# A change to a kernel

A Trainium2 kernel in Tile for eight cores. Each change is traced through the code before it is run; then its result is given, and at the end why.

## The inputs

From the reference program:

~~~python
kernel_name = 'mk_early_fusion_d1_tok_img1024_r4_447c3b'
~~~

The reference program's inputs, by name, type and shape, before any split over the cores:

~~~text
x: bfloat16 [16, 512, 256, 4]
txt: bfloat16 [16, 128, 256]
L0_tok_weight: bfloat16 [256, 4]
L0_tok_weighted_sum: bfloat16 [256, 256]
L0_attn_ln_g: bfloat16 [256]
L0_attn_ln_b: bfloat16 [256]
L0_attn_Wq: bfloat16 [256, 256]
L0_attn_bq: bfloat16 [256]
L0_attn_Wk: bfloat16 [256, 256]
L0_attn_bk: bfloat16 [256]
L0_attn_Wv: bfloat16 [256, 256]
L0_attn_bv: bfloat16 [256]
L0_attn_Wo: bfloat16 [256, 256]
L0_attn_bo: bfloat16 [256]
L0_ffn_router_w: bfloat16 [8, 256]
L0_ffn_w1: bfloat16 [8, 256, 1024]
L0_ffn_b1: bfloat16 [8, 1024]
L0_ffn_w2: bfloat16 [8, 1024, 256]
L0_ffn_b2: bfloat16 [8, 256]
~~~

## The kernel

This version passes the check below.

~~~python
import numpy as np
import concourse.bass as bass
import concourse.tile as tile
from concourse import mybir
from concourse.replica_groups import get_dma_mask_from_physical, logical_to_physical_core_id
AF = mybir.ActivationFunctionType
ALU = mybir.AluOpType
AX = mybir.AxisListType
F32 = mybir.dt.float32
BF = mybir.dt.bfloat16
F16 = mybir.dt.float16
I32 = mybir.dt.int32
U32 = mybir.dt.uint32
PSUM = bass.MemoryType.PSUM
DRAM = bass.MemoryType.DRAM
ENG = mybir.EngineType
NC = 8
NG = 3
TILES = ((("t", 0), ("t", 1), ("x", 0), ("x", 1)), (("x", 2), ("x", 3), ("x", 4), ("x", 5)), (("x", 6), ("x", 7)))
TT = tuple(len(t) for t in TILES)
TM = max(TT)
NF = 2
FT = (((0, 0), (0, 1), (0, 2), (0, 3), (1, 0), (1, 1)), ((1, 2), (1, 3), (2, 0), (2, 1)))
FN = tuple(len(t) for t in FT)
R = 256
E = 8
EPS = 1e-5
CAP = 1920.0
MAGIC = float(0x5F3759DF)
def input_shard_spec():
    ax = ("core_a", "core_b", "hbm")
    return {"x": (None, ax, None, None), "txt": (None, ax, None)}
def _consts():
    p = np.arange(128)
    t, b = p // 16, p % 16
    cols = {}
    cols["negid"] = -np.eye(128)
    cols["lstr"] = p[:, None] < p[None, :]
    cols["ones"] = np.ones((128, 128))
    cols["sb"] = b[:, None] == b[None, :]
    cols["st"] = (b[:, None] == b[None, :]) & (t[:, None] < t[None, :])
    cols["ind"] = b[:, None] == np.arange(16)[None, :]
    lb = np.zeros((128, 128))
    lb[0:16] = np.arange(16)[:, None] < b[None, :]
    bt = np.zeros((128, 128))
    bt[0:16] = np.arange(16)[:, None] == b[None, :]
    cols["lb"] = lb
    cols["bt"] = bt
    cols["hm"] = p[:, None] // 16 == np.arange(8)[None, :]
    names, off, parts = {}, 0, []
    for k, v in cols.items():
        names[k] = (off, v.shape[1])
        off += v.shape[1]
        parts.append(v.astype(np.float32))
    packed = np.concatenate(parts, 1).astype(np.float32)
    cm = np.zeros((8, 16, 8), np.float32)
    for c in range(8):
        cm[c] = (np.arange(8) < c)[None, :]
    return names, packed, cm.reshape(8, 128)
def kernel(tc, ins, outs):
    nc = tc.nc
    out = outs[0]
    names, packed, cmt = _consts()
    d_packed = nc.inline_tensor(packed.astype(np.float16), name="c_packed")
    d_ident = nc.inline_tensor(np.eye(128, dtype=np.float16), name="c_ident")
    d_cm = nc.inline_tensor(cmt, name="c_cm")
    from contextlib import ExitStack
    with ExitStack() as st:
        W = st.enter_context(tc.tile_pool(name="w", bufs=1))
        WE = st.enter_context(tc.tile_pool(name="we", bufs=1))
        A = st.enter_context(tc.tile_pool(name="a", bufs=1))
        L = st.enter_context(tc.tile_pool(name="l", bufs=2))
        PT = st.enter_context(tc.tile_pool(name="pt", bufs=2, space=PSUM))
        PM = st.enter_context(tc.tile_pool(name="pm", bufs=3, space=PSUM))
        FM = st.enter_context(tc.tile_pool(name="fm", bufs=3, space=PSUM))
        DR = st.enter_context(tc.tile_pool(name="dr", bufs=1, space=DRAM))
        nc.scalar.preload_act_table_set("exp_and_others")
        ident = W.tile([128, 128], F16, name="ident")
        nc.scalar.dma_start(ident[:], d_ident[:, :])
        identb = W.tile([128, 128], BF, name="identb")
        nc.vector.tensor_copy(identb[:], ident[:])
        x = ins["x"]
        txt = ins["txt"]
        xt = {}
        def load_tile(g, j, eng):
            a = j % 2
            kind, n = TILES[g][j - a]
            t0 = 8 * n
            if kind == "x":
                t = L.tile([128, 1024], BF, name="xin", bufs=8)
                eng.dma_start(t[:], x[:, t0:t0 + 16, :, :].rearrange("b (t a) i d -> a t b (i d)", a=2)[a])
            else:
                t = L.tile([128, 256], BF, name="junk")
                eng.dma_start(t[:], txt[:, t0:t0 + 16, :].rearrange("b (t a) d -> a t b d", a=2)[a])
            xt[g, j] = t
        wsum = W.tile([128, 2, 256], BF, name="wsum")
        wtk = W.tile([128, 2, 4], BF, name="wtk")
        nc.sync.dma_start(wsum[:], ins["L0_tok_weighted_sum"][:, :].rearrange("(k p) i -> p k i", p=128))
        nc.scalar.dma_start(wtk[:], ins["L0_tok_weight"][:, :].rearrange("(k p) d -> p k d", p=128))
        for j in (2, 3, 0, 1):
            load_tile(0, j, nc.sync if j % 2 == 0 else nc.scalar)
        QBs = [[W.tile([128, 8, 128 * TM], F16, name=f"QB{i}{m}") for m in range(2)] for i in range(2)]
        def zero(eng, t, n):
            for f in range(0, n, 2 * 2304):
                eng.memset(t[:, f:min(n, f + 2 * 2304)].bitcast(F32), 0.0)
        zero(nc.gpsimd, QBs[0][1][:].rearrange("p a b -> p (a b)"), 4096)
        cst = W.tile([128, packed.shape[1]], F16, name="cst")
        nc.gpsimd.dma_start(cst[:], d_packed[:, :])
        cn = {k: cst[:, o:o + n] for k, (o, n) in names.items()}
        vec = W.tile([16, 128], BF, name="vec")
        for i, nm in enumerate(["ln_g", "ln_b", "bq", "bk", "bv"]):
            nc.gpsimd.dma_start(vec[2 * i:2 * i + 2, :], ins["L0_attn_" + nm][:].rearrange("(k f) -> k f", k=2))
        wqkvo = {}
        for i, nm in enumerate("qkvo"):
            t = L.tile([128, 2, 256], BF, name="ys", bufs=4)
            (nc.scalar if i % 2 == 0 else nc.sync).dma_start(t[:], ins["L0_attn_W" + nm][:, :].rearrange("(k p) e -> p k e", p=128))
            wqkvo[nm] = t
        for g in (1, 2):
            for j in range(TT[g]):
                load_tile(g, j, nc.sync)
        rw = W.tile([8, 256], BF, name="rw")
        nc.gpsimd.dma_start(rw[:], ins["L0_ffn_router_w"][:, :])
        bo = W.tile([1, 256], BF, name="bo")
        nc.gpsimd.dma_start(bo[:], ins["L0_attn_bo"][:].rearrange("(a f) -> a f", a=1))
        KMs = [W.tile([128, 2, 2, 1152], F16, name=f"KM{i}") for i in range(2)]
        V1 = [W.tile([128, TT[g], 16, 17], F16, name=f"V1{g}") for g in range(NG)]
        zero(nc.vector, KMs[0][:].rearrange("p a b c -> p (a b c)"), 4608)
        for g in range(NG):
            nc.gpsimd.memset(V1[g][:, :, :, 16:17], 1.0)
        zero(nc.gpsimd, KMs[1][:].rearrange("p a b c -> p (a b c)"), 4608)
        zero(nc.gpsimd, QBs[1][1][:].rearrange("p a b -> p (a b)"), 4096)
        sel = W.tile([128, TM, 256], F16, name="sel")
        nc.gpsimd.tensor_copy(sel[:], ident[:, 1:1 + TM].unsqueeze(2).to_broadcast([128, TM, 256]))
        cTs = [W.tile([128, 128], F16, name=f"cT{g}") for g in range(NG)]
        for t in cTs:
            nc.gpsimd.memset(t[:], 0.0)
        b12 = W.tile([128, 1280], BF, name="b12")
        nc.gpsimd.memset(b12[:].bitcast(F32), 0.0)
        nc.gpsimd.dma_start(b12[0:8, 0:1024], ins["L0_ffn_b1"][:, :])
        nc.gpsimd.dma_start(b12[0:8, 1024:1280], ins["L0_ffn_b2"][:, :])
        pid = nc.sync.partition_id()
        cmask = W.tile([16, 8], F32, name="cmask")
        nc.sync.dma_start(cmask[:], d_cm[bass.ds(pid, 1), :].rearrange("a (p f) -> (a p) f", p=16))
        wex = {}
        def load_w(e, w, gate=None):
            w1v = w[:, 0:2048].rearrange("p (k f) -> p k f", k=2)
            w2v = w[:, 2048:4096].rearrange("p (c d) -> p c d", c=8)
            if gate is not None:
                nc.vector.tensor_copy(w[:, 2047:2049], gate)
            nc.sync.dma_start(w1v, ins["L0_ffn_w1"][e, :, :].rearrange("(k p) f -> p k f", p=128))
            nc.sync.dma_start(w2v, ins["L0_ffn_w2"][e, :, :].rearrange("(c p) d -> p c d", p=128))
            wex[e] = (w1v, w2v)
        for e in range(2):
            load_w(e, WE.tile([128, 4096], BF, name=f"wx{e}"))
        islot = W.tile([128, E * R // 2], F16, name="islot")
        nc.gpsimd.iota(islot[:], pattern=[[1, E * R // 2]], base=0, channel_multiplier=0, allow_small_or_imprecise_dtypes=True)
        rev = W.tile([128, 8], F32, name="rev")
        nc.gpsimd.iota(rev[:], pattern=[[-1, 8]], base=8, channel_multiplier=0, allow_small_or_imprecise_dtypes=True)
        yTs = [W.tile([128, 2, R], BF, name=f"yT{i}") for i in range(2)]
        for t in yTs:
            nc.gpsimd.memset(t[:], 0.0)
        hm = W.tile([128, 8], F32, name="hm")
        w2a = L.tile([128, 2, 256, 4], F16, name="hT")
        for k in range(2):
            nc.vector.tensor_tensor(
                w2a[:, k, :, :], wsum[:, k, :].unsqueeze(2).to_broadcast([128, 256, 4]),
                wtk[:, k, :].unsqueeze(1).to_broadcast([128, 256, 4]), ALU.mult)
        w2t = L.tile([128, 8, 256], F16, name="hT")
        for k in range(2):
            pt = FM.tile([128, 8, 128], F16, name="fm")
            for c in range(8):
                nc.tensor.transpose(pt[:, c, :], w2a[:, k, :, :].rearrange("p i d -> p (i d)")[:, 128 * c:128 * c + 128], ident[:])
            nc.scalar.copy(w2t[:, :, 128 * k:128 * k + 128], pt[:])
        bias = W.tile([128, 3, 2], F32, name="bias")
        bq4 = W.tile([128, 2], F32, name="bq4")
        woh = W.tile([128, 2, 256], F16, name="woh")
        rwT = W.tile([128, 2, 8], F16, name="rwT")
        wf = {}
        def prep():
            nc.vector.tensor_copy(hm[:], cn["hm"])
            pt = FM.tile([128, 16], BF, name="fm")
            nc.tensor.transpose(pt[:, 0:10], vec[0:10, :], identb[0:10, 0:10])
            vT = W.tile([128, 16], F32, name="vT")
            nc.vector.tensor_copy(vT[:, 0:10], pt[:, 0:10])
            vTb = W.tile([128, 16], BF, name="vTb")
            nc.vector.tensor_copy(vTb[:, 0:10], pt[:, 0:10])
            for nm in "qkv":
                t = W.tile([128, 2, 256], F16, name="wf" + nm)
                for k in range(2):
                    nc.vector.tensor_scalar(out=t[:, k, :], in0=wqkvo[nm][:, k, :], scalar1=vT[:, k:k + 1], scalar2=None, op0=ALU.mult)
                wf[nm] = t
            pb = FM.tile([128, 8], F32, name="fm")
            for ni, nm in enumerate("qkv"):
                for m in range(2):
                    for k in range(2):
                        nc.tensor.matmul(pb[:, 2 * ni + m:2 * ni + m + 1], lhsT=wqkvo[nm][:, k, 128 * m:128 * m + 128],
                                         rhs=vTb[:, 2 + k:3 + k], start=(k == 0), stop=(k == 1))
            nc.vector.tensor_tensor(bias[:].rearrange("p a b -> p (a b)"), pb[:, 0:6], vT[:, 4:10], ALU.add)
            nc.vector.tensor_scalar(out=bq4[:], in0=bias[:, 0, :], scalar1=0.25, scalar2=None, op0=ALU.mult)
            bvh = W.tile([128, 2], F16, name="bvh")
            nc.vector.tensor_copy(bvh[:], bias[:, 2, :])
            nc.vector.tensor_copy(woh[:], wqkvo["o"][:])
            yield
            pbo = FM.tile([1, 256], F32, name="fm")
            for m in range(2):
                nc.tensor.matmul(pbo[:], lhsT=bvh[:, m:m + 1], rhs=woh[:, m, :], start=(m == 0), stop=(m == 1))
            bof = W.tile([1, 256], F16, name="bof")
            nc.vector.tensor_tensor(bof[:], pbo[:], bo[:], ALU.add)
            nc.gpsimd.tensor_copy(sel[0:1, :, :], bof[:].unsqueeze(1).to_broadcast([1, TM, 256]))
            pt = FM.tile([128, 2, 8], BF, name="fm")
            for k in range(2):
                nc.tensor.transpose(pt[:, k, :], rw[:, 128 * k:128 * k + 128], identb[0:8, 0:8])
            nc.vector.tensor_copy(rwT[:], pt[:])
            yield
        lgj = W.tile([128, sum(FN), 8], F32, name="lgj")
        cpj = W.tile([128, sum(FN)], F32, name="cpj")
        cntl = W.tile([16, NF, 2, 8], F32, name="cntl")
        nc.gpsimd.memset(cntl[:], 0.0)
        yd = [DR.tile([E * R, 256], BF, name=f"yd{g}") for g in range(NF)]
        rb2 = W.tile([128, 4096], BF, name="rb2")
        rbuf = {}
        st_g = [dict() for _ in range(NG)]
        st_f = [dict() for _ in range(NF)]
        X3 = [A.tile([128, FN[f], 256], BF, name=f"x3b{f}") for f in range(NF)]
        PLG = [A.tile([128, FN[f], 8], F32, name=f"plg{f}") for f in range(NF)]
        def fkind(f, i):
            c, j = FT[f][i]
            return TILES[c][j]
        def rsqrt(eng, y, v, n):
            t = L.tile([128, n], F32, name=f"nt{n}")
            eng.tensor_scalar(out=y.bitcast(I32), in0=v.bitcast(I32), scalar1=-0.5, scalar2=MAGIC, op0=ALU.mult, op1=ALU.add)
            for _ in range(2):
                if eng is nc.vector:
                    eng.scalar_tensor_tensor(out=t[:], in0=y, scalar=-0.5, in1=y, op0=ALU.mult, op1=ALU.mult)
                    eng.tensor_tensor(t[:], t[:], v, ALU.mult)
                    eng.scalar_tensor_tensor(out=y, in0=t[:], scalar=1.5, in1=y, op0=ALU.add, op1=ALU.mult)
                else:
                    eng.tensor_tensor(t[:], y, y, ALU.mult)
                    eng.tensor_tensor(t[:], t[:], v, ALU.mult)
                    eng.tensor_scalar(out=t[:], in0=t[:], scalar1=-0.5, scalar2=1.5, op0=ALU.mult, op1=ALU.add)
                    eng.tensor_tensor(y, y, t[:], ALU.mult)
        def chain(g):
            S = st_g[g]
            T = TT[g]
            NP = T // 2
            N = 128 * T
            def mmt(shape, dt):
                return FM.tile(shape, dt, name="fm") if S.get("alt") else PM.tile(shape, dt, name="mm")
            def trt(shape, dt):
                return FM.tile(shape, dt, name="fm") if S.get("alt") else PT.tile(shape, dt, name="tr")
            h = A.tile([128, T, 256], F16, name=f"h{g}")
            stt = A.tile([128, T, 6], F32, name=f"st{g}")
            mv = A.tile([128, T, 2], F32, name=f"mv{g}")
            for j in range(T):
                if TILES[g][j][0] == "t":
                    nc.vector.tensor_copy(h[:, j, :], xt[g, j][:])
                    nc.vector.bn_stats(stt[:, j, :], xt[g, j][:])
                else:
                    pt = trt([128, 8, 128], BF)
                    for c in range(8):
                        nc.tensor.transpose(pt[:, c, :], xt[g, j][:, 128 * c:128 * c + 128], identb[:])
                    xT = L.tile([128, 8, 128], BF, name="xT")
                    if j % 2 == 0 and g == 0:
                        nc.vector.tensor_copy(xT[:], pt[:])
                    else:
                        nc.scalar.copy(xT[:], pt[:])
                    ph = mmt([128, 256], F32)
                    for c in range(8):
                        nc.tensor.matmul(ph[:], lhsT=xT[:, c, :], rhs=w2t[:, c, :], start=(c == 0), stop=(c == 7))
                    nc.vector.bn_stats(stt[:, j, :], ph[:])
                    nc.scalar.copy(h[:, j, :], ph[:])
                nc.vector.bn_aggr(mv[:, j, :], stt[:, j, :])
                yield "tok"
            ve = A.tile([128, 2, T], F32, name=f"ve{g}")
            eng = nc.vector if g == 0 else nc.gpsimd
            eng.tensor_scalar(out=ve[:, 1, :], in0=mv[:, :, 1], scalar1=1.0 + EPS, scalar2=EPS * EPS, op0=ALU.mult, op1=ALU.add)
            eng.tensor_scalar(out=ve[:, 0, :], in0=mv[:, :, 1], scalar1=EPS, scalar2=None, op0=ALU.add)
            rr = A.tile([128, 2, T], F32, name=f"rr{g}")
            rsqrt(eng, rr[:].rearrange("p a b -> p (a b)"), ve[:].rearrange("p a b -> p (a b)"), 2 * T)
            yield "ln1"
            zT = A.tile([128, 2, N], F16, name=f"zT{g % 2}")
            for pr_ in range(NP):
                z = L.tile([128, 2, 256], F16, name="z")
                for u in range(2):
                    i = 2 * pr_ + u
                    nc.vector.tensor_scalar(out=z[:, u, :], in0=h[:, i, :], scalar1=mv[:, i, 0:1], scalar2=rr[:, 1, i:i + 1], op0=ALU.subtract, op1=ALU.mult)
                pt = trt([128, 2, 256], F16)
                for u in range(2):
                    for k in range(2):
                        nc.tensor.transpose(pt[:, k, 128 * u:128 * u + 128], z[:, u, 128 * k:128 * k + 128], ident[:])
                if pr_ == 0:
                    nc.vector.tensor_copy(zT[:, :, 256 * pr_:256 * pr_ + 256], pt[:])
                else:
                    nc.scalar.copy(zT[:, :, 256 * pr_:256 * pr_ + 256], pt[:])
                yield "z"
            qT = A.tile([128, 2, N], F16, name=f"qT{g % 2}")
            QB = [QBs[g % 2][m][:, :, 0:N] for m in range(2)]
            S["QB"] = QB
            for m in (1, 0):
                for c0 in range(0, N, 512):
                    cw = min(512, N - c0)
                    pi = mmt([128, cw], F32)
                    for k in range(2):
                        nc.tensor.matmul(pi[:], lhsT=wf["q"][:, k, 128 * m:128 * m + 128], rhs=zT[:, k, c0:c0 + cw], start=(k == 0), stop=(k == 1))
                    nc.scalar.activation(qT[:, m, c0:c0 + cw], pi[:], AF.Identity, scale=0.25, bias=bq4[:, m:m + 1])
                for hh in range(8):
                    if m == 0 and g < 2:
                        nc.vector.tensor_scalar(out=QB[0][:, hh, :], in0=qT[:, m, :], scalar1=hm[:, hh:hh + 1], scalar2=None, op0=ALU.mult)
                    else:
                        nc.sync.dma_start(QB[m][16 * hh:16 * hh + 16, hh, :], qT[16 * hh:16 * hh + 16, m, :])
                yield "q"
            cc6 = L.tile([128, 8], F16, name="cc6")
            nc.gpsimd.memset(cc6[:], 1.0)
            nc.vector.scalar_tensor_tensor(out=cc6[:, 1:1 + T], in0=mv[:, :, 0], scalar=-1.0, in1=rr[:, 0, :], op0=ALU.mult, op1=ALU.mult)
            r1p = A.tile([128, T], F32, name=f"r1p{g}")
            nc.vector.tensor_scalar(out=r1p[:], in0=rr[:, 0, :], scalar1=1.0, scalar2=None, op0=ALU.add)
            sm2 = A.tile([128, 2, T], F32, name=f"sm2{g}")
            mn2 = A.tile([128, T], F32, name=f"mn2{g}")
            def keys(p_):
                KM = KMs[p_ % 2]
                for m in range(2):
                    pk = mmt([128, 256], F32)
                    for k in range(2):
                        nc.tensor.matmul(pk[:], lhsT=wf["k"][:, k, 128 * m:128 * m + 128], rhs=zT[:, k, 256 * p_:256 * p_ + 256], start=(k == 0), stop=(k == 1))
                    dg = KM[:, m, :, :].rearrange("p a (j c) -> p a j c", c=144)[:, :, :, 0:16]
                    src = pk[:].rearrange("p (a j b) -> p a j b", a=2, j=8)
                    nc.scalar.activation(dg, src, AF.Identity, bias=bias[:, 1, m:m + 1])
            def vals(p_):
                pv = mmt([128, 2, 256], F32)
                for u in range(2):
                    a = 2 * p_ + u
                    for k in range(2):
                        nc.tensor.matmul(pv[:, u, :], lhsT=zT[:, k, 128 * a:128 * a + 128], rhs=wf["v"][:, k, :], start=(k == 0), stop=(k == 1))
                nc.scalar.copy(V1[g][:, 2 * p_:2 * p_ + 2, :, 0:16], pv[:].rearrange("p u (h d) -> p u h d", h=16))
            keys(0)
            yield "k"
            r2 = A.tile([128, T], F32, name=f"r2{g}")
            def pair(p_):
                sl = slice(2 * p_, 2 * p_ + 2)
                KM = KMs[p_ % 2]
                ps = mmt([128, 2, 2, 128], F32)
                for u in range(2):
                    a = 2 * p_ + u
                    for m in range(2):
                        for j in range(8):
                            nc.tensor.matmul(ps[:, u, m, :].rearrange("p (h s) -> p h s", h=8), lhsT=KM[:, m, u, 128 * j:128 * j + 128],
                                             rhs=QB[m][:, :, 128 * a + 16 * j:128 * a + 16 * j + 16], start=(j == 0 and m == 0 and u == 0), stop=(j == 7), skip_group_check=True)
                sc = L.tile([128, 4, 128], F16, name="sc")
                nc.scalar.copy(sc[:], ps[:].rearrange("p u m c -> p (u m) c"))
                if p_ + 1 < NP:
                    keys(p_ + 1)
                yield "s1"
                pt = trt([128, 4, 128], F16)
                for um in range(4):
                    nc.tensor.transpose(pt[:, um, :], sc[:, um, :], ident[:])
                vals(p_)
                mx = L.tile([128, 4, 8], F16, name="mx")
                nc.vector.tensor_reduce(mx[:], pt[:].rearrange("p m (t q) -> p m t q", t=8), axis=AX.X, op=ALU.max)
                mxb = L.tile([128, 4, 8, 16], F16, name="mxb")
                nc.vector.tensor_copy(mxb[:], mx[:].unsqueeze(3).to_broadcast([128, 4, 8, 16]))
                yield "s2a"
                for um in range(4):
                    nc.tensor.matmul(ps[:, um // 2, um % 2, :], lhsT=mxb[:, um, :, :].rearrange("p t q -> p (t q)"), rhs=cn["negid"], start=False, stop=True, skip_group_check=True)
                Ex = L.tile([128, 2, 16, 16], F16, name="Ex")
                nc.scalar.activation(Ex[:], ps[:].rearrange("p u m (h s) -> p u (m h) s", h=8), AF.Exp)
                EB = L.tile([128, 2, 16, 128], F16, name="EB")
                for t in range(8):
                    if t < 6:
                        nc.vector.tensor_scalar(out=EB[:, :, :, 16 * t:16 * t + 16], in0=Ex[:], scalar1=hm[:, t:t + 1], scalar2=None, op0=ALU.mult)
                    else:
                        nc.scalar.activation(EB[:, :, :, 16 * t:16 * t + 16], Ex[:], AF.Copy, scale=hm[:, t:t + 1])
                if p_ == 0:
                    pt = trt([8, 128], F16)
                    nc.tensor.transpose(pt[:], cc6[:], ident[:])
                    nc.vector.tensor_copy(cTs[g][0:8, :], pt[:])
                yield "s2b"
                on = L.tile([128, 2, 16, 16], F16, name="on")
                for u in range(2):
                    a = 2 * p_ + u
                    po = mmt([128, 16, 17], F32)
                    for hh in range(16):
                        nc.tensor.matmul(po[:, hh, :], lhsT=EB[:, u, hh, :], rhs=V1[g][:, a, hh, :], start=True, stop=True)
                    rc = L.tile([128, 16], F32, name="rc")
                    nc.vector.reciprocal(rc[:], po[:, :, 16])
                    nc.vector.tensor_tensor(on[:, u], po[:, :, 0:16], rc[:].unsqueeze(2).to_broadcast([128, 16, 16]), ALU.mult)
                yield "o1"
                pt = trt([128, 2, 2, 128], F16)
                for u in range(2):
                    for m in range(2):
                        nc.tensor.transpose(pt[:, u, m, :], on[:, u].rearrange("p h d -> p (h d)")[:, 128 * m:128 * m + 128], ident[:])
                oT = L.tile([128, 2, 2, 128], F16, name="oT")
                nc.scalar.copy(oT[:], pt[:])
                yield "o2a"
                pw = mmt([128, 2, 256], F32)
                for u in range(2):
                    a = 2 * p_ + u
                    nc.tensor.matmul(pw[:, u, :], lhsT=cTs[g][:], rhs=sel[:, a, :], start=True, stop=False)
                    for m in range(2):
                        nc.tensor.matmul(pw[:, u, :], lhsT=oT[:, u, m, :], rhs=woh[:, m, :], start=False, stop=(m == 1))
                for u in range(2):
                    a = 2 * p_ + u
                    nc.vector.scalar_tensor_tensor(out=h[:, a, :], in0=h[:, a, :], scalar=r1p[:, a:a + 1], in1=pw[:, u, :], op0=ALU.mult, op1=ALU.add, accum_out=sm2[:, 0, a:a + 1])
                for u in range(2):
                    a = 2 * p_ + u
                    junk = L.tile([128, 256], BF, name="junk")
                    nc.scalar.activation(junk[:], h[:, a, :], AF.Square, accum_out=sm2[:, 1, a:a + 1])
                yield "o2b"
                ve2 = L.tile([128, 2], F32, name="ve2")
                eng = nc.gpsimd if g == 0 else nc.vector
                eng.tensor_scalar(out=mn2[:, sl], in0=sm2[:, 0, sl], scalar1=1.0 / 256, scalar2=None, op0=ALU.mult)
                eng.tensor_scalar(out=ve2[:], in0=sm2[:, 1, sl], scalar1=1.0 / 256, scalar2=EPS, op0=ALU.mult, op1=ALU.add)
                msq = L.tile([128, 2], F32, name="msq")
                eng.tensor_tensor(msq[:], mn2[:, sl], mn2[:, sl], ALU.mult)
                eng.tensor_tensor(ve2[:], ve2[:], msq[:], ALU.subtract)
                rsqrt(eng, r2[:, sl], ve2[:], 2)
                yield "x0"
                x3 = L.tile([128, 2, 256], F16, name="x3")
                for u in range(2):
                    i = 2 * p_ + u
                    nc.vector.tensor_scalar(out=x3[:, u, :], in0=h[:, i, :], scalar1=mn2[:, i:i + 1], scalar2=r2[:, i:i + 1], op0=ALU.subtract, op1=ALU.mult)
                f, i0 = next((f, FT[f].index((g, 2 * p_))) for f in range(NF) if (g, 2 * p_) in FT[f])
                nc.gpsimd.tensor_copy(X3[f][:, i0:i0 + 2, :], x3[:])
                yield "x1a"
                pt = trt([128, 2, 2, 128], F16)
                for u in range(2):
                    for k in range(2):
                        nc.tensor.transpose(pt[:, u, k, :], x3[:, u, 128 * k:128 * k + 128], ident[:])
                x3T = L.tile([128, 2, 2, 128], F16, name="x3T")
                nc.scalar.copy(x3T[:], pt[:])
                yield "x1b"
                pl = mmt([128, 2, 8], F32)
                for u in range(2):
                    for k in range(2):
                        nc.tensor.matmul(pl[:, u, :], lhsT=x3T[:, u, k, :], rhs=rwT[:, k, :], start=(k == 0), stop=(k == 1))
                nc.vector.tensor_copy(PLG[f][:, i0:i0 + 2, :], pl[:])
                yield "x1c"
            S["pair"] = pair
            S["h"] = h
            yield "ready"
        def route(g):
            S = st_f[g]
            T = FN[g]
            plg = PLG[g]
            def mmt(shape, dt):
                return PM.tile(shape, dt, name="mm")
            revb = rev[:].unsqueeze(1).to_broadcast([128, T, 8])
            mxl = L.tile([128, T], F32, name=f"mxl{g}")
            nc.vector.tensor_reduce(mxl[:], plg[:], axis=AX.X, op=ALU.max)
            mxlb = mxl[:].unsqueeze(2).to_broadcast([128, T, 8])
            oh = L.tile([128, T, 8], F32, name=f"oh0{g}")
            nc.vector.tensor_tensor(oh[:], plg[:], mxlb, ALU.is_equal)
            nc.vector.tensor_tensor(oh[:], oh[:], revb, ALU.mult)
            am = L.tile([128, T], F32, name=f"am{g}")
            nc.vector.tensor_reduce(am[:], oh[:], axis=AX.X, op=ALU.max)
            ohb = A.tile([128, T, 8], F16, name=f"ohb{g}")
            nc.vector.tensor_tensor(ohb[:], revb, am[:].unsqueeze(2).to_broadcast([128, T, 8]), ALU.is_equal)
            lg = lgj[:, sum(FN[:g]):sum(FN[:g + 1]), :]
            nc.vector.tensor_tensor(lg, plg[:], mxlb, ALU.subtract)
            pr = mmt([128, T + 1, 8], F32)
            nc.tensor.matmul(pr[:, 0:T, :], lhsT=cn["lstr"], rhs=ohb[:], start=True, stop=False, skip_group_check=True)
            for sh in range(1, T + 1):
                nc.tensor.matmul(pr[:, sh:T + 1, :], lhsT=cn["ones"], rhs=ohb[:, 0:T + 1 - sh, :], start=False, stop=(sh == T), skip_group_check=True)
            ne = A.tile([128, 8], I32, name=f"ne{g}")
            nc.vector.tensor_scalar(out=ne[:], in0=pr[:, T, :], scalar1=1.0, scalar2=float(R), op0=ALU.max, op1=ALU.min)
            es = L.tile([128, T], F32, name=f"es{g}")
            nc.vector.tensor_scalar(out=es[:], in0=am[:], scalar1=-float(R), scalar2=8.0 * R, op0=ALU.mult, op1=ALU.add)
            rk8 = L.tile([128, T, 8], F32, name=f"rk8{g}")
            rk = L.tile([128, T], F32, name=f"rk{g}")
            nc.vector.tensor_tensor(rk8[:], pr[:, 0:T, :], ohb[:], ALU.mult)
            nc.vector.tensor_reduce(rk[:], rk8[:], axis=AX.X, op=ALU.add)
            sid2 = A.tile([128, 2, T], F32, name=f"sid2{g}")
            nc.vector.tensor_scalar(out=sid2[:, 0, :], in0=rk[:], scalar1=float(R) - 0.5, scalar2=8192.0, op0=ALU.is_ge, op1=ALU.mult)
            nc.vector.tensor_tensor(rk[:], es[:], rk[:], ALU.add)
            nc.vector.tensor_tensor(sid2[:, 0, :], sid2[:, 0, :], rk[:], ALU.add)
            nc.vector.tensor_scalar(out=sid2[:, 1, :], in0=sid2[:, 0, :], scalar1=-4.0 * R, scalar2=None, op0=ALU.add)
            sidu = A.tile([128, T], U32, name=f"sidu{g}")
            nc.vector.tensor_copy(sidu[:], sid2[:, 0, :])
            S["ne"], S["sid2"], S["sidu"], S["ohb"], S["lg"] = ne, sid2, sidu, ohb, lg
            pc = mmt([16, 2, 8], F32)
            for sg, kind in enumerate("xt"):
                js = [j for j in range(T) if fkind(g, j)[0] == kind]
                for j in js:
                    nc.tensor.matmul(pc[:, sg, :], lhsT=cn["ind"], rhs=ohb[:, j, :], start=(j == js[0]), stop=(j == js[-1]))
                if js:
                    nc.vector.tensor_copy(cntl[:, g, sg, :], pc[:, sg, :])
        def chosen(g0, g1):
            t0, t1 = sum(FN[:g0]), sum(FN[:g1])
            lg = lgj[:, t0:t1, :]
            nc.scalar.activation(lg, lg, AF.Tanh, scale=0.5)
            dn = L.tile([128, t1 - t0, 8], F32, name=f"dn{t0}")
            nc.vector.tensor_scalar(out=dn[:], in0=lg, scalar1=-1.0, scalar2=1.0, op0=ALU.mult, op1=ALU.add)
            nc.vector.reciprocal(dn[:], dn[:])
            nc.vector.scalar_tensor_tensor(out=lg, in0=lg, scalar=1.0, in1=dn[:], op0=ALU.add, op1=ALU.mult)
            cp = cpj[:, t0:t1]
            nc.vector.tensor_reduce(cp, lg, axis=AX.X, op=ALU.add)
            nc.vector.reciprocal(cp, cp)
            for g in range(g0, g1):
                st_f[g]["cp"] = cpj[:, sum(FN[:g]):sum(FN[:g + 1])]
        wide = []
        def ffn(g, order):
            S = st_f[g]
            T = FN[g]
            ne = S["ne"]
            x3 = X3[g]
            Pc = {}
            def build_p(hf):
                for i in range(T):
                    P = L.tile([128, 4, R], BF, name="xin", bufs=8)
                    nc.vector.tensor_scalar(out=P[:].rearrange("p e r -> p (e r)"), in0=islot[:], scalar1=S["sid2"][:, hf, i:i + 1], scalar2=None, op0=ALU.is_equal)
                    Pc[hf, i] = P
            def dispatch(n):
                e = order[n]
                if n == 2:
                    build_p(1)
                rv = nc.tensor.value_load(ne[0:1, e:e + 1])
                sr = nc.tensor.shape_register(e)
                nc.tensor.move_shape([sr], [[(1, rv)]])
                ra = nc.scalar.value_load(ne[0:1, e:e + 1])
                sa = nc.scalar.shape_register(e)
                nc.scalar.move_shape([sa], [[(1, ra), (R, 2)]])
                sb = nc.tensor.shape_register(8 + e)
                nc.tensor.move_shape([sb], [[(0, rv)]])
                px = FM.tile([128, 2, R], F32, name="fm") if not wide else PM.tile([128, 2, R], F32, name="mm")
                for k in range(2):
                    for i in range(T):
                        nc.tensor.matmul(px[:, k, :].shape_from_register(sr), lhsT=x3[:, i, 128 * k:128 * k + 128],
                                         rhs=Pc[e // 4, i][:, e % 4, :].shape_from_register(sr), start=(i == 0), stop=(i == T - 1))
                xs = L.tile([128, 2, R], BF, name="xs")
                nc.scalar.activation(xs[:].shape_from_register(sa), px[:].shape_from_register(sa), AF.Copy)
                return e, xs, sr, sb, sa
            def flush(e, yT):
                pt = FM.tile([128, 2, 256], BF, name="fm") if not wide else PT.tile([128, 2, 256], BF, name="tr")
                for s in range(2):
                    for k in range(2):
                        nc.tensor.transpose(pt[:, s, 128 * k:128 * k + 128], yT[:, k, 128 * s:128 * s + 128], identb[:])
                ys = L.tile([128, 2, 256], BF, name="ys", bufs=4)
                nc.scalar.copy(ys[:], pt[:])
                nc.sync.dma_start(yd[g][R * e:R * e + R, :].rearrange("(s p) d -> p s d", p=128), ys[:])
            def mm1(e, xs, sr, sb, sa, hT, h4):
                w1t = wex[e][0]
                for q in (2 * h4, 2 * h4 + 1):
                    ph = FM.tile([128, 2, R], F32, name="fm")
                    for cc in range(2):
                        c = 2 * q + cc
                        o = ph[:, cc, :].shape_from_register(sr)
                        nc.tensor.matmul(o, lhsT=b12[:, 128 * c:128 * c + 128], rhs=identb[:, e:e + 1].to_broadcast([128, R]).shape_from_register(sb), start=True, stop=False)
                        for k in range(2):
                            nc.tensor.matmul(o, lhsT=w1t[:, k, 128 * c:128 * c + 128], rhs=xs[:, k, :].shape_from_register(sr), start=False, stop=(k == 1))
                    nc.scalar.activation(hT[:, 2 * q:2 * q + 2, :].shape_from_register(sa), ph[:].shape_from_register(sa), AF.Gelu)
            def mm2(n, e, sr, sb, sa, hT):
                w2e = wex[e][1]
                py = FM.tile([128, 2, R], F32, name="fm") if not wide else PM.tile([128, 2, R], F32, name="mm")
                for k in range(2):
                    o = py[:, k, :].shape_from_register(sr)
                    nc.tensor.matmul(o, lhsT=b12[:, 1024 + 128 * k:1152 + 128 * k], rhs=identb[:, e:e + 1].to_broadcast([128, R]).shape_from_register(sb), start=True, stop=False)
                    for c in range(8):
                        nc.tensor.matmul(o, lhsT=w2e[:, c, 128 * k:128 * k + 128], rhs=hT[:, c, :].shape_from_register(sr), start=False, stop=(c == 7))
                yT = yTs[n % 2]
                nc.scalar.activation(yT[:].shape_from_register(sa), py[:].shape_from_register(sa), AF.Copy)
                return (e, yT)
            build_p(0)
            yield
            cur = dispatch(0)
            yield
            prev = None
            for n in range(8):
                e, xs, sr, sb, sa = cur
                hT = L.tile([128, 8, R], BF, name="hT")
                mm1(e, xs, sr, sb, sa, hT, 0)
                if prev is not None:
                    pend = mm2(*prev)
                mm1(e, xs, sr, sb, sa, hT, 1)
                yield
                if n < 7:
                    cur = dispatch(n + 1)
                if prev is not None:
                    flush(*pend)
                prev = (n, e, sr, sb, sa, hT)
                yield
            flush(*mm2(*prev))
            yg = A.tile([128, T, 256], BF, name=f"x3b{g}")
            for i in range(T):
                nc.gpsimd.indirect_dma_start(out=yg[:, i, :], out_offset=None, in_=yd[g][:, :],
                                             in_offset=bass.IndirectOffsetOnAxis(ap=S["sidu"][:, i:i + 1], axis=0))
            S["yg"] = yg
        cnta = W.tile([16, NC, 16 * NF], F32, name="cnta")
        allb = W.tile([128, 8], F16, name="allb")
        nc.gpsimd.memset(allb[:], 0.0)
        base = W.tile([128, NF, 2, 8], F16, name="base")
        nc.gpsimd.memset(base[:], 0.0)
        def exchange():
            with tc.collective(replica_groups=[list(range(8))], shared_outs=[cnta[:]], sems=1) as cc:
                (rv,) = cc.sems
                inc = cc.remote_dma_broadcast_einops(cnta[:], cntl[:].rearrange("p a b e -> p (a b e)"), remote_sem=rv, repeat="R p f -> S p R f")
                cc.wait_inc(rv, inc, acquire=[cnta[:]])
            tot = W.tile([16, 2, 8, NC], F32, name="tot")
            v = cnta[:].rearrange("p c (g s e) -> p g s e c", g=NF, s=2)
            nc.vector.tensor_tensor(tot[:], v[:, 0], v[:, 1], ALU.add)
            for g in range(2, NF):
                nc.vector.tensor_tensor(tot[:], tot[:], v[:, g], ALU.add)
            sm = W.tile([16, 2, 8], F32, name="sm")
            nc.vector.tensor_reduce(sm[:], tot[:], axis=AX.X, op=ALU.add)
            nc.vector.tensor_tensor(allb[0:16, :], sm[:, 0, :], sm[:, 1, :], ALU.add)
            nc.vector.tensor_tensor(tot[:].rearrange("p s e c -> p (s e) c"), tot[:].rearrange("p s e c -> p (s e) c"),
                                    cmask[:].unsqueeze(1).to_broadcast([16, 16, 8]), ALU.mult)
            pre = W.tile([16, 2, 8], F32, name="pre")
            nc.vector.tensor_reduce(pre[:], tot[:], axis=AX.X, op=ALU.add)
            nc.vector.tensor_tensor(pre[:, 1, :], pre[:, 1, :], sm[:, 0, :], ALU.add)
            nc.vector.tensor_copy(base[0:16, 0, :, :], pre[:])
            for g in range(1, NF):
                nc.vector.tensor_tensor(base[0:16, g, :, :], base[0:16, g - 1, :, :], cntl[:, g - 1, :, :], ALU.add)
            for g in range(NF):
                S = st_f[g]
                T = FN[g]
                ohb = S["ohb"]
                pq = PM.tile([128, T, 8], F32, name="mm")
                nc.tensor.matmul(pq[:], lhsT=cn["st"], rhs=ohb[:], start=True, stop=False, skip_group_check=True)
                for kind in "xt":
                    js = [j for j in range(T) if fkind(g, j)[0] == kind]
                    if js:
                        for i0 in js[::2]:
                            nc.tensor.matmul(pq[:, i0, :], lhsT=cn["st"], rhs=ohb[:, i0 + 1, :], start=False, stop=False, skip_group_check=True)
                            nc.tensor.matmul(pq[:, i0 + 1, :], lhsT=cn["st"], rhs=ohb[:, i0, :], start=False, stop=False, skip_group_check=True)
                            nc.tensor.matmul(pq[:, i0 + 1, :], lhsT=ident[:], rhs=ohb[:, i0, :], start=False, stop=False, skip_group_check=True)
                            for i2 in range(js[0], i0):
                                for i in (i0, i0 + 1):
                                    nc.tensor.matmul(pq[:, i, :], lhsT=cn["sb"], rhs=ohb[:, i2, :], start=False, stop=False, skip_group_check=True)
                for i in range(T):
                    sg = 0 if fkind(g, i)[0] == "x" else 1
                    nc.tensor.matmul(pq[:, i, :], lhsT=cn["lb"], rhs=allb[:], start=False, stop=False, skip_group_check=True)
                    nc.tensor.matmul(pq[:, i, :], lhsT=cn["bt"], rhs=base[:, g, sg, :], start=False, stop=True, skip_group_check=True)
                q8 = L.tile([128, T, 8], F32, name=f"q8{g}")
                nc.vector.tensor_tensor(q8[:], pq[:], ohb[:], ALU.mult)
                gt = A.tile([128, T], F32, name=f"gt{g}")
                nc.vector.tensor_reduce(gt[:], q8[:], axis=AX.X, op=ALU.add)
                nc.vector.tensor_scalar(out=gt[:], in0=gt[:], scalar1=CAP - 0.5, scalar2=None, op0=ALU.is_lt)
                S["gt"] = gt
        def combine(g):
            S = st_f[g]
            nc.vector.tensor_tensor(S["gt"][:], S["gt"][:], S["cp"], ALU.mult)
            for i in range(FN[g]):
                nc.vector.scalar_tensor_tensor(out=S["yg"][:, i, :], in0=S["yg"][:, i, :], scalar=S["gt"][:, i:i + 1], in1=st_g[FT[g][i][0]]["h"][:, FT[g][i][1], :], op0=ALU.mult, op1=ALU.add)
        def send(cc, g):
            fin = st_f[g]["yg"]
            rv = cc.sems[sum(FN[:g]) // 2:sum(FN[:g + 1]) // 2]
            for arm in tc.SwitchCoreId([ENG.Pool], n=128):
                r = arm.logical % 8
                dst = logical_to_physical_core_id(arm.logical - r)
                mask = get_dma_mask_from_physical(arm.pa.phys, dst)
                pa = type(arm.pa).from_phys(dst, node_id=arm.node_id_4)
                for p_ in range(FN[g] // 2):
                    cc.remote_dma(rbuf[g][p_][:, r, :, :], fin[:, 2 * p_:2 * p_ + 2, :], remote_sem=rv[p_],
                                  pid=pa.pnc, routing_id=pa.rid, dma_engine_mask=mask)
                if r == 0:
                    n = 0
                    for q in range(8):
                        src = logical_to_physical_core_id(arm.logical + q)
                        n += bin(get_dma_mask_from_physical(src, arm.pa.phys)).count("1")
                    for p_ in range(FN[g] // 2):
                        cc.wait_inc(rv[p_], n, acquire=[rbuf[g][p_]])
        def store(g, engs, ps):
            qs = [{ENG.SP: nc.sync, ENG.Activation: nc.scalar, ENG.Pool: nc.gpsimd}[e] for e in engs]
            for arm in tc.SwitchCoreId(engs, n=128):
                if arm.logical % 8 == 0:
                    for p_ in ps:
                        kind, n0 = fkind(g, 2 * p_)
                        for r in range(8):
                            p0 = 64 * r + 8 * n0 if kind == "x" else 512 + 16 * r + 8 * n0
                            eng = qs[r % len(engs)]
                            eng.dma_start(out[:, p0:p0 + 16, :].rearrange("b (t a) d -> t b (a d)", a=2), rbuf[g][p_][:, r, :, :].rearrange("p a d -> p (a d)"))
        def go(it, n=99):
            for _ in range(n):
                if next(it, StopIteration) is StopIteration:
                    return
        def until(it, *tags):
            while True:
                t = next(it, None)
                if t is None or t in tags:
                    return
        ch = [chain(g) for g in range(NG)]
        pp_ = prep()
        for g in range(1, NG):
            st_g[g]["alt"] = True
        go(ch[0], 4)
        go(pp_, 1)
        go(ch[0], 1)
        go(ch[0], 2)
        go(ch[1], 1)
        go(ch[0], 2)
        go(pp_)
        go(ch[0], 2)
        go(ch[1], 3)
        hooks = {0: [(1, 3)], 1: [(1, 2), (2, 1)], 2: [(1, 2), (2, 2)], 3: [(2, 2)], 4: [(2, 1)], 5: [(2, 2)]}
        starts = [0, 1, 3, 4, 6]
        pairs = [(0, 0), (0, 1), (1, 0), (1, 1), (2, 0)]
        live = {}
        first = 13
        fr = None
        for rd in range(0, 16):
            if rd == 1:
                for e in range(2, 4):
                    load_w(e, WE.tile([128, 4096], BF, name=f"wx{e}"), st_g[0]["QB"][1][:, 0, 0:2])
            if rd == first:
                for g in range(1, NG):
                    st_g[g]["alt"] = False
                chosen(0, 1)
                fr = ffn(0, [0, 1, 2, 3, 4, 5, 6, 7])
                go(fr, 1)
            for i, (g, p) in enumerate(pairs):
                k = rd - starts[i]
                if k == 0:
                    live[i] = st_g[g]["pair"](p)
                if 0 <= k < 10:
                    go(live[i], 1)
                if k == 9 and i in (2, 4):
                    route(0 if i == 2 else 1)
            for (g, n) in hooks.get(rd, ()):
                go(ch[g], n)
            if fr is not None:
                go(fr, 2)
            if rd in (5, 7):
                for m in range(2):
                    load_w(4 + m + rd - 5, QBs[1 if rd == 5 else 0][m][:].rearrange("p a b -> p (a b)").bitcast(BF))
        wide.append(1)
        exchange()
        f1 = ffn(1, [0, 1, 2, 3, 4, 5, 6, 7])
        go(fr, 15)
        go(f1, 1)
        go(fr)
        v4 = lambda t: t.rearrange("p (r a d) -> p r a d", r=8, a=2)
        bufs = [v4(KMs[i][:].rearrange("p a b c -> p (a b c)")[:, 0:4096].bitcast(BF)) for i in range(2)]
        bufs += [v4(L.tile([128, 4096], BF, name="EB")[:]) for i in range(2)] + [v4(rb2[:])]
        rbuf[0], rbuf[1] = bufs[0:3], bufs[3:5]
        with tc.collective(replica_groups=[list(range(8))], shared_outs=bufs, sems=sum(FN) // 2) as cc:
            with tc.manual_schedule(engines={ENG.SP, ENG.DVE}):
                go(f1, 5)
                chosen(1, 2)
                go(f1, 2)
                combine(0)
                send(cc, 0)
                store(0, [ENG.Pool], [0])
                go(f1)
                store(0, [ENG.SP], [1, 2])
                combine(1)
                send(cc, 1)
                store(1, [ENG.SP, ENG.Activation, ENG.Pool], [0, 1])
~~~

## The check

Each version is built for the chip and then run in the instruction-level simulator with its race detector on. The run must end, and the outputs must be finite and agree with the reference within bounds. A version can fail by a data race, a semaphore race, a deadlock, NaN or inf, wrong values, a read of memory that it has not written, or a refusal by the build. The simulator fills memory that was never written with NaN and refuses most reads of bytes that still belong to an earlier tile. Tile gives a tile its slot at its first write; tiles of one tag take their slots in the order in which the code first writes them, while other ready work may be reordered; a deadlock over slots is found when the kernel is built.

## Change 1, to the kernel above

~~~diff
--- before.py
+++ after.py
@@ -23,6 +23,7 @@
 FT = (((0, 0), (0, 1), (0, 2), (0, 3), (1, 0), (1, 1)), ((1, 2), (1, 3), (2, 0), (2, 1)))
 FN = tuple(len(t) for t in FT)
 R = 256
+RC = 100
 E = 8
 EPS = 1e-5
 CAP = 1920.0
@@ -156,6 +157,8 @@
         nc.gpsimd.iota(islot[:], pattern=[[1, E * R // 2]], base=0, channel_multiplier=0, allow_small_or_imprecise_dtypes=True)
         rev = W.tile([128, 8], F32, name="rev")
         nc.gpsimd.iota(rev[:], pattern=[[-1, 8]], base=8, channel_multiplier=0, allow_small_or_imprecise_dtypes=True)
+        spill = W.tile([128, max(FN)], F32, name="spill")
+        nc.gpsimd.iota(spill[:], pattern=[[128, max(FN)]], base=E * R, channel_multiplier=1, allow_small_or_imprecise_dtypes=True)
         yTs = [W.tile([128, 2, R], BF, name=f"yT{i}") for i in range(2)]
         for t in yTs:
             nc.gpsimd.memset(t[:], 0.0)
@@ -216,7 +219,7 @@
         cpj = W.tile([128, sum(FN)], F32, name="cpj")
         cntl = W.tile([16, NF, 2, 8], F32, name="cntl")
         nc.gpsimd.memset(cntl[:], 0.0)
-        yd = [DR.tile([E * R, 256], BF, name=f"yd{g}") for g in range(NF)]
+        yd = [DR.tile([E * R + 128 * FN[g], 256], BF, name=f"yd{g}") for g in range(NF)]
         rb2 = W.tile([128, 4096], BF, name="rb2")
         rbuf = {}
         st_g = [dict() for _ in range(NG)]
@@ -460,8 +463,11 @@
             nc.tensor.matmul(pr[:, 0:T, :], lhsT=cn["lstr"], rhs=ohb[:], start=True, stop=False, skip_group_check=True)
             for sh in range(1, T + 1):
                 nc.tensor.matmul(pr[:, sh:T + 1, :], lhsT=cn["ones"], rhs=ohb[:, 0:T + 1 - sh, :], start=False, stop=(sh == T), skip_group_check=True)
-            ne = A.tile([128, 8], I32, name=f"ne{g}")
-            nc.vector.tensor_scalar(out=ne[:], in0=pr[:, T, :], scalar1=1.0, scalar2=float(R), op0=ALU.max, op1=ALU.min)
+            ne = A.tile([128, 9], I32, name=f"ne{g}")
+            nc.vector.tensor_scalar(out=ne[:, 0:8], in0=pr[:, T, :], scalar1=1.0, scalar2=float(RC), op0=ALU.max, op1=ALU.min)
+            nm = L.tile([128, 1], F32, name=f"nm{g}")
+            nc.vector.tensor_reduce(nm[:], pr[:, T, :], axis=AX.X, op=ALU.max)
+            nc.vector.tensor_copy(ne[:, 8:9], nm[:])
             es = L.tile([128, T], F32, name=f"es{g}")
             nc.vector.tensor_scalar(out=es[:], in0=am[:], scalar1=-float(R), scalar2=8.0 * R, op0=ALU.mult, op1=ALU.add)
             rk8 = L.tile([128, T, 8], F32, name=f"rk8{g}")
@@ -469,9 +475,13 @@
             nc.vector.tensor_tensor(rk8[:], pr[:, 0:T, :], ohb[:], ALU.mult)
             nc.vector.tensor_reduce(rk[:], rk8[:], axis=AX.X, op=ALU.add)
             sid2 = A.tile([128, 2, T], F32, name=f"sid2{g}")
-            nc.vector.tensor_scalar(out=sid2[:, 0, :], in0=rk[:], scalar1=float(R) - 0.5, scalar2=8192.0, op0=ALU.is_ge, op1=ALU.mult)
+            ovf = L.tile([128, T], F32, name=f"ovf{g}")
+            spl = L.tile([128, T], F32, name=f"spl{g}")
+            nc.vector.tensor_scalar(out=ovf[:], in0=rk[:], scalar1=float(RC) - 0.5, scalar2=None, op0=ALU.is_ge)
             nc.vector.tensor_tensor(rk[:], es[:], rk[:], ALU.add)
-            nc.vector.tensor_tensor(sid2[:, 0, :], sid2[:, 0, :], rk[:], ALU.add)
+            nc.vector.tensor_tensor(spl[:], spill[:, 0:T], rk[:], ALU.subtract)
+            nc.vector.tensor_tensor(spl[:], spl[:], ovf[:], ALU.mult)
+            nc.vector.tensor_tensor(sid2[:, 0, :], rk[:], spl[:], ALU.add)
             nc.vector.tensor_scalar(out=sid2[:, 1, :], in0=sid2[:, 0, :], scalar1=-4.0 * R, scalar2=None, op0=ALU.add)
             sidu = A.tile([128, T], U32, name=f"sidu{g}")
             nc.vector.tensor_copy(sidu[:], sid2[:, 0, :])
@@ -578,11 +588,43 @@
                 prev = (n, e, sr, sb, sa, hT)
                 yield
             flush(*mm2(*prev))
+            yield "pre"
             yg = A.tile([128, T, 256], BF, name=f"x3b{g}")
             for i in range(T):
                 nc.gpsimd.indirect_dma_start(out=yg[:, i, :], out_offset=None, in_=yd[g][:, :],
                                              in_offset=bass.IndirectOffsetOnAxis(ap=S["sidu"][:, i:i + 1], axis=0))
             S["yg"] = yg
+        def dense(g):
+            S = st_f[g]
+            ne, x3 = S["ne"], X3[g]
+            rv = nc.values_load(ne[0:1, 8:9])
+            with tc.If(rv > RC):
+                for i in range(FN[g]):
+                    oh = L.tile([128, 8], F32, name="ohd")
+                    nc.vector.tensor_copy(oh[:], S["ohb"][:, i, :])
+                    pt = PM.tile([128, 2, 128], BF, name="mm")
+                    for k in range(2):
+                        nc.tensor.transpose(pt[:, k, :], x3[:, i, 128 * k:128 * k + 128], identb[:])
+                    xd = L.tile([128, 2, R], BF, name="xs")
+                    nc.scalar.copy(xd[:, :, 0:128], pt[:])
+                    acc = L.tile([128, 2, 256], BF, name="ys", bufs=4)
+                    nc.vector.memset(acc[:], 0.0)
+                    for e in range(8):
+                        w1t, w2e = wex[e]
+                        ob = identb[:, e:e + 1].to_broadcast([128, 128])
+                        hd = L.tile([128, 8, R], BF, name="hT")
+                        for c in range(8):
+                            ph = PM.tile([128, 128], F32, name="mm")
+                            nc.tensor.matmul(ph[:], lhsT=b12[:, 128 * c:128 * c + 128], rhs=ob, start=True, stop=False)
+                            for k in range(2):
+                                nc.tensor.matmul(ph[:], lhsT=w1t[:, k, 128 * c:128 * c + 128], rhs=xd[:, k, 0:128], start=False, stop=(k == 1))
+                            nc.scalar.activation(hd[:, c, 0:128], ph[:], AF.Gelu)
+                        py = PM.tile([128, 256], F32, name="mm")
+                        nc.tensor.matmul(py[:], lhsT=ob, rhs=b12[:, 1024:1280], start=True, stop=False)
+                        for c in range(8):
+                            nc.tensor.matmul(py[:], lhsT=hd[:, c, 0:128], rhs=w2e[:, c, :], start=False, stop=(c == 7))
+                        nc.vector.scalar_tensor_tensor(out=acc[:, 0, :], in0=py[:], scalar=oh[:, e:e + 1], in1=acc[:, 0, :], op0=ALU.mult, op1=ALU.add)
+                    nc.sync.dma_start(yd[g][E * R + 128 * i:E * R + 128 * i + 128, :], acc[:, 0, :])
         cnta = W.tile([16, NC, 16 * NF], F32, name="cnta")
         allb = W.tile([128, 8], F16, name="allb")
         nc.gpsimd.memset(allb[:], 0.0)
@@ -726,6 +768,7 @@
         f1 = ffn(1, [0, 1, 2, 3, 4, 5, 6, 7])
         go(fr, 15)
         go(f1, 1)
+        dense(0)
         go(fr)
         v4 = lambda t: t.rearrange("p (r a d) -> p r a d", r=8, a=2)
         bufs = [v4(KMs[i][:].rearrange("p a b c -> p (a b c)")[:, 0:4096].bitcast(BF)) for i in range(2)]
@@ -739,6 +782,8 @@
                 combine(0)
                 send(cc, 0)
                 store(0, [ENG.Pool], [0])
+                go(f1, 9)
+                dense(1)
                 go(f1)
                 store(0, [ENG.SP], [1, 2])
                 combine(1)
~~~

### Trace

1. The diff, hunk by hunk.
   - `RC = 100` is a new per-expert capacity.
   - `spill` [128, 6] F32 holds 2048 + 128·i + p.
   - `yd[g]` grows to 2048 + 128·FN[g] rows: 2816 and 2560.
   - `route`: `ne` has a ninth column, the maximum count. The other eight clamp at 100. `ovf` and `spl` replace the index of overflowed tokens.
   - `ffn`: a `yield "pre"` between the last flush and the `yg` tile.
   - `dense(g)`: a value load and a `tc.If`, with tags `ohd`, `xs`, `ys`, `hT` and `mm`. It reads X3[g], `ohb`, `b12` and `wex`, and writes the spill rows of yd[g].
   - Schedule: `dense(0)` between `go(f1, 1)` and `go(fr)`; `go(f1, 9)` and `dense(1)` before the later `go(f1)`.

2. Index arithmetic in `route`. Is `rk` used in the right order? `ovf` is taken from the rank before `es` is added. Then `rk` becomes slot = 256·e + rank, `spl = (spill - rk)·ovf`, and the sum is `rk` or `spill`. For token p=5, tile 2, rank 130, the result is 2048+256+5 = 2309. For rank 40 of expert 3 it is 808. Both are exact in F32. The largest index is 2048+767 = 2815, inside 2816 rows. For group 1 it is 2048+511 = 2559, inside 2560.

3. Can a spilled token match `islot` (0..1023)? Half 0 compares against at least 2048. Half 1 compares against at least 2048-1024 = 1024. Neither matches, so such a token enters no P matrix. `islot` values below 1024 are exact in F16. Ranks 0..99 are covered by `ne` clamped at 100. Closed by `scalar2=float(RC)`.

4. Writers of the new operands. `spill` is written by the iota before any route. `ne[:, 8:9]` is written from `nm`, which reduces `pr[:, T, :]` in PSUM on VectorE, a legal read. `nm`, `ovf` and `spl` are each fully written before use. The second `tensor_tensor` inputs are all in SBUF and start at partition 0.

5. Body of `dense`. The transpose output is BF from BF input, unit step and even runs, so the pairs fall on aligned words. `ph` is 512 bytes and `py` 1 KiB, each within one bank. Bias: `ob` selects row e of `b12`, which gives b1 for `ph`. With `ob` stationary it gives b2[e, :] on every output partition. `acc` is memset before accumulation, and one `oh` column per token is nonzero, so rounding is slight. The output row is 2048+128i+p, matching `spill`. GpSimd touches no PSUM. The arithmetic is sound.

6. Where does `fr` stand when `dense(0)` is traced? Number the `next` calls on an `ffn` generator. Call 1 runs `build_p(0)`, call 2 `dispatch(0)`, and calls 3 to 18 are the two yields for each n = 0..7. Call 19 runs the last `flush` and stops at `"pre"`. Call 20 creates `yg`, issues the gathers and ends. At rd 13, `go(fr, 1)` is call 1 and `go(fr, 2)` makes calls 2 and 3. Rd 14 makes 4 and 5, and rd 15 makes 6 and 7.

7. Then `go(fr, 15)` would make calls 8 to 22. Call 19 yields `"pre"`, a string, and `go` tests only for StopIteration, so it goes on. Call 20 runs the gathers and returns StopIteration. So all of `fr` is traced before `dense(0)`, and the later `go(fr)` does nothing. The new yield does not hold the gathers back.

8. What does that do to the data? The gather `in_=yd[g][:, :]` reads all 2816 rows, while only rows 0..2047 have been written, by eight flushes. `dense(0)` writes rows 2048 and up, traced later. Group 0 has 768 tokens over 8 experts, mean 96, so some count above 100 is nearly certain and its token would fetch an unwritten row, NaN in the simulator. That is one failure if the build gets so far.

9. Does the build get so far? Look at the slots. `X3[0]` is `A.tile([128, FN[f], 256], BF, name=f"x3b{f}")` and `yg` is `A.tile([128, T, 256], BF, name=f"x3b{g}")`. Pool `A` has `bufs=1`, so both share the single slot of tag `x3b0`. `yg` gets the slot at its first write, the first gather of call 20, and only once X3[0] is released. The release waits for every accessor of X3[0].

10. Who accesses X3[0]? `tensor_copy(X3[f]...)` in the pairs, the dispatch matmuls, and now `nc.tensor.transpose(pt[:, k, :], x3[:, i, ...])` in `dense(0)`, with `x3 = X3[g]`. So the gather waits for `dense(0)`'s transposes. Could the scheduler simply move `dense(0)` ahead? Its body ends with `nc.sync.dma_start(yd[g][E * R + 128 * i:...], acc[:, 0, :])`, a write into rows that the earlier-traced gather reads through `yd[g][:, :]`. That write-after-read edge puts the store behind the gather. An `If` is scheduled as one discrete unit, so the transposes cannot leave it and run ahead of the store.

11. The cycle is thus: gather → slot of `x3b0` → release of X3[0] → the `If` block of `dense(0)` → write-after-read on yd[0] → gather. Even without treating the block as one unit, the six gathers all read yd[0], and the tile-1 transpose is still an accessor of X3[0]. The block's indivisibility is what makes the cycle firm. It depends on no runtime count, since both sides are traced whatever `rv > RC` yields.

12. Same question for group 1. Calls on `f1`: 1 + 5 + 2 = 8, then `go(f1, 9)` reaches 17, the first half of n = 7. `dense(1)` follows, and calls 18 to 20 come after. Here the gathers and the `yg` write follow the dense reads and stores, so no such cycle arises. One `hT` of n = 7 stays live across `dense(1)` while `bufs=2`. Allocation from a free pool leaves one slot for `hd`, so that is tight but not shown to block.

13. Space: the new SBUF tiles with new tags are a few dozen bytes each, and those under `xs`, `ys` and `hT` fit the slots of these tags, so growth is small. The lines defining `values_load` are not printed, so nothing is concluded about them.

14. Weighing. Two faults share one cause, the unchanged `go(fr, 15)` running past `"pre"`. The NaN rows would need a simulation. The slot cycle on `x3b0` between `yg`, X3[0] and yd[0] is met earlier, when the schedule is made, and on every input. The forecast is a deadlock over slots, found by the build.

Verdict before the run: it deadlocks (chance of passing: 3 in 100).

### Result

The version deadlocked.

~~~text
concourse.bass_interp.DeadlockException: Deadlock detected!
Tile fm_5134 (needed by I-5135, InstMatmult from kernel.py::556) is waiting for a slot of tag 'fm' (without tag= or offset=, a tile's tag is its name) of pool 'fm' (bufs=3); all of that tag's slots are held by fm_5110, fm_5118, fm_5126.
Tile x3b0_2484 (needed by I-2487, InstDMACopy from kernel.py::594) is waiting for a slot of tag 'x3b0' (without tag= or offset=, a tile's tag is its name) of pool 'a' (bufs=1); all of that tag's slots are held by x3b0_250.
If the tiles on a line above must be live at the same time, raise bufs= for their tag or give some of them another tag.
Core 0, ins I-2518, BassTileConditionalBlock from kernel.py::601 deadlocked waiting for instruction I-2502, InstDMACopy from kernel.py::594 to complete in instruction I-2518
Core 0, ins I-2518, BassTileConditionalBlock from kernel.py::601 deadlocked waiting for instruction I-2496, InstDMACopy from kernel.py::594 to complete in instruction I-2518
Core 0, ins I-5099, InstMatmult from kernel.py::536 deadlocked waiting for instruction I-5064, InstMatmult from kernel.py::623 to start in instruction I-5099
Core 0, ins I-5100, InstMatmult from kernel.py::536 deadlocked waiting for instruction I-5099, InstMatmult from kernel.py::536 to start in instruction I-5100
Core 0, ins I-5100, InstMatmult from kernel.py::536 deadlocked waiting for instruction I-5064, InstMatmult from kernel.py::623 to start in instruction I-5100
Core 0, ins I-5101, InstMatmult from kernels/tile_own_f
~~~

## Trying a fix

Steps 7 and 9 to 11 found it: `x3b0_2484` is `yg`, held off by `x3b0_250`, `X3[0]`; block I-2518 (line 601) waits for gathers I-2496 and I-2502 (594). The message is cut. `go(fr, 15)` must stop at call 19; `until` would stop at bare yields.

~~~diff
--- before.py
+++ after.py
@@ -767,5 +767,5 @@
         exchange()
         f1 = ffn(1, [0, 1, 2, 3, 4, 5, 6, 7])
-        go(fr, 15)
+        go(fr, 12)
         go(f1, 1)
         dense(0)
~~~

Seven calls precede, so 12 more end at call 19, `"pre"`. `dense(0)` then writes its spill rows and last reads `X3[0]` before call 20 issues the gathers, which removes both the cycle and the unwritten rows. The main risk is `dense(1)` at call 17: one `hT` stays held, leaving one slot for `hd`, and an `If` stands inside the manual schedule. The conditional value load is also untested, so passing is more likely than not. Chance of passing: 66 in 100.

The patched version deadlocked.

~~~text
concourse.bass_interp.DeadlockException: Deadlock detected!
Tile hT_6358 (needed by I-6348, BassTileConditionalBlock from kernel.py::601) is waiting for a slot of tag 'hT' (without tag= or offset=, a tile's tag is its name) of pool 'l' (bufs=2); only 1 of that tag's slots is held (by hT_6288), but this control-flow block can't start until as many are free as its body uses.
If the tiles on a line above must be live at the same time, raise bufs= for their tag or give some of them another tag.
Core 0, ins I-8059, InstTensorCopy from kernel.py::547 deadlocked waiting for instruction I-7635, InstMemset from kernel.py::611 to start in instruction I-8059
Core 0, ins I-8060, InstDMACopy from kernel.py::548 deadlocked waiting for instruction I-8059, InstTensorCopy from kernel.py::547 to complete in instruction I-8060
[cut]
~~~

### A second try, on top of the first

The first fault is gone: no line printed now names `x3b0`. A second one that it hid shows; the rest is cut. Block I-6348 (line 601), `dense(1)`, starts only when as many slots are free as its body uses. `hT` has two, the body's `hd` tiles use both, and `hT_6288` holds one. `go(f1, 9)` brings 8 calls to 17, after `mm1` of n = 7 wrote that tile. Its last reader, `mm2` in `flush(*mm2(*prev))`, runs in call 19, traced behind the block, whose memset (611) holds up the copy at 547. The change's `go(f1, 9)` sets it off. Both `hT` tiles must be dead before the block and the gathers still behind it, so f1 must halt at `"pre"`, call 19. More `bufs=` would cost space, and one more would not do: the body's `hd` tiles would use that slot too.

~~~diff
--- before.py
+++ after.py
@@ -783,5 +783,5 @@
                 send(cc, 0)
                 store(0, [ENG.Pool], [0])
-                go(f1, 9)
+                go(f1, 11)
                 dense(1)
                 go(f1)
~~~

Calls 9 to 19 finish every `mm2` and `flush` of f1, so both `hT` slots and those of `xs`, `ys` and `mm` can be released before `dense(1)`. Call 20 still allocates `yg` and gathers afterwards, so the spill rows come first. `dense(0)` already stands at the same point of `fr`. What remains is the manual order of SP and DVE around the `If`, or a fault seen only in simulation: a race, or the numbers of the dense path. Chance of passing: 80 in 100.

The patched version passed the check.

The run confirms the order: stopped at `"pre"` both times, each `dense` comes before its gathers. It was not run on a chip. The patch cures both faults and keeps the whole change. "Both `hT` tiles must be dead" is too strong: another tag for `hd` would also avoid the shared slots. No run tested `go(f1, 11)` alone.

## Why change 1 failed

The first fault is decided by the code together with Tile's rule for an `If`. `yg` shares a name with `X3[0]` in a pool of `bufs=1`, and the block that reads `X3[0]` is scheduled as one unit, so its transposes cannot go ahead without its store. The passing kernel had no late reader of `X3[0]` and no later write to `yd[0]`.

The second fault has a rule of its own, which the second message states: a control-flow block cannot start until as many slots of a tag are free as its body uses. One free `hT` slot, which `hd` tiles could take in turn outside a block, is therefore not enough for `dense(1)`. Before the change, `hT` was used only outside any `If`, so two slots served.

On a chip. The build stops while the instructions are being ordered, so no program exists and nothing reaches a chip.

The trace in hindsight. The forecast was right, and the cause was the one reported. Steps 6 and 7 decided it with the count of resumptions, and steps 9 to 11 close the cycle of which the message prints two links. Step 8's unwritten rows were never reached; the patched version does not have that fault, since `dense(0)` is traced ahead of the gathers. Its "nearly certain" count above 100 is an estimate from a mean of 96. Step 12 counted the one free `hT` slot rightly, but left open whether that blocks; the first try's run showed that it does, because the block needs its slots free before it starts. The verdict did not count this second fault, which the first one hid. Step 13 left `values_load` open; the patched version builds and passes with it.

To carry over. When a yield is added to a generator so that code can run between two phases, count the resumptions that each `go(it, n)` permits. If the driver overshoots, check whether the inserted block reads a tile whose slot the later phase takes while also writing what that phase reads. If the inserted code is an `If`, check also that each tag of its body can have as many slots free before it starts as the body uses.
